# A change to a kernel

A Trainium2 kernel in Tile for eight cores. Each change is traced through the code before it is run; then its result is given, and at the end why.

## The reference

~~~python
import numpy as np
import jax
import jax.numpy as jnp
def _softmax(x, axis=-1):
    return jax.nn.softmax(x, axis=axis)
def _gelu(x):
    return jax.nn.gelu(x, approximate=True)
def _silu(x):
    return jax.nn.silu(x)
def _sigmoid(x):
    return jax.nn.sigmoid(x)
def _layernorm(x, axis=-1, eps=1e-05):
    m = jnp.mean(x, axis=axis, keepdims=True)
    v = jnp.var(x, axis=axis, keepdims=True)
    return (x - m) / jnp.sqrt(v + eps)
def _scatter_add(tgt, idx, src, axis=0):
    return tgt.at[idx].add(src)
def _segment_sum(src, seg, n):
    return jax.ops.segment_sum(src, seg, n)
kernel_name = 'mk_flamingo_gated_d1_seqx_r8_78bc29'
def setup_float32(seed: int=0):
    np.random.seed(seed)
    _w = jnp.asarray
    def _rec_inputs():
        import jax
        import jax.numpy as jnp
        _rk = jax.random.key(0)
        x = -0.000125 + 0.9999 * jax.random.normal(jax.random.fold_in(_rk, 1), (4, 512, 128), jnp.float32)
        _lenS = 512 - jax.random.randint(jax.random.fold_in(_rk, 7), (4,), 0, max(1, 512 // 4) + 1, jnp.int32)
        _lenS2 = 77 - jax.random.randint(jax.random.fold_in(_rk, 8), (4,), 0, max(1, 77 // 4) + 1, jnp.int32)
        _ctx_768P = jax.random.normal(jax.random.fold_in(_rk, 11), (4, 16, 96), jnp.float32)
        _ctx_768c = jax.random.dirichlet(jax.random.fold_in(_rk, 511), 0.3 * jnp.ones((16,), jnp.float32), (4, 77))
        _ctx_768t = jnp.einsum('bsk,bkd->bsd', _ctx_768c, _ctx_768P)
        _ctx_768t = _ctx_768t * jax.lax.rsqrt(jnp.mean(jnp.square(_ctx_768t)) + 1e-12) * 0.953939
        ctx_768 = 0.00272024 + 0.999456 * (_ctx_768t + 0.3 * jax.random.normal(jax.random.fold_in(_rk, 611), (4, 77, 96), jnp.float32))
        _g = jax.random.normal(jax.random.fold_in(_rk, 9001), (2, 1), jnp.float32)
        _g = jnp.sign(_g) * jnp.maximum(jnp.abs(_g), 1.0) + (_g == 0) * 1.0
        g_xattn = _g[0]
        g_ffn = _g[1]
        return (x, ctx_768, g_xattn, g_ffn)
    x, ctx_768, g_xattn, g_ffn = _rec_inputs()
    def _L0_xattn_setup():
        import jax, jax.numpy as jnp
        import numpy as np
        QUERY_DIM = 128
        CONTEXT_DIM = 96
        HEADS = 8
        DIM_HEAD = 64
        INNER = HEADS * DIM_HEAD
        key = jax.random.key(0)
        ks = jax.random.split(key, 7)
        B, S, L = (8, 512, 77)
        x = jax.random.normal(ks[0], (B, S, QUERY_DIM), dtype=jnp.float32)
        context = jax.random.normal(ks[1], (B, L, CONTEXT_DIM), dtype=jnp.float32)
        Wq = jax.random.normal(ks[2], (QUERY_DIM, INNER), dtype=jnp.float32) * QUERY_DIM ** (-0.5)
        Wk = jax.random.normal(ks[3], (CONTEXT_DIM, INNER), dtype=jnp.float32) * CONTEXT_DIM ** (-0.5)
        Wv = jax.random.normal(ks[4], (CONTEXT_DIM, INNER), dtype=jnp.float32) * CONTEXT_DIM ** (-0.5)
        Wo = jax.random.normal(ks[5], (INNER, QUERY_DIM), dtype=jnp.float32) * INNER ** (-0.5)
        bo = jax.random.normal(ks[6], (QUERY_DIM,), dtype=jnp.float32) * 0.01
        return {'x': x, 'context': context, 'Wq': Wq, 'Wk': Wk, 'Wv': Wv, 'Wo': Wo, 'bo': bo}
    _L0_xattn_all = _L0_xattn_setup()
    _L0_xattn_in = {k: v for k, v in _L0_xattn_all.items() if k in ('Wq', 'Wk', 'Wv', 'Wo', 'bo')}
    del _L0_xattn_all
    def _L0_ffn_setup():
        import jax, jax.numpy as jnp
        import numpy as np
        B, S, D, E, F = (2, 256, 128, 8, 512)
        key = jax.random.key(0)
        ks = jax.random.split(key, 4)
        return {'hidden_states': jax.random.normal(ks[0], (B, S, D), dtype=jnp.float32), 'Wr': jax.random.normal(ks[1], (D, E), dtype=jnp.float32) * (1.0 / np.sqrt(D)), 'W1': jax.random.normal(ks[2], (E, D, F), dtype=jnp.float32) * (1.0 / np.sqrt(D)), 'b1': jnp.zeros((E, F), dtype=jnp.float32), 'W2': jax.random.normal(ks[3], (E, F, D), dtype=jnp.float32) * (1.0 / np.sqrt(F)), 'b2': jnp.zeros((E, D), dtype=jnp.float32)}
    _L0_ffn_all = _L0_ffn_setup()
    _L0_ffn_in = {k: v for k, v in _L0_ffn_all.items() if k in ('Wr', 'W1', 'b1', 'W2', 'b2')}
    del _L0_ffn_all
    return {'x': x, 'ctx_768': ctx_768, 'g_xattn': g_xattn, 'g_ffn': g_ffn, 'L0_xattn_Wq': _L0_xattn_in['Wq'], 'L0_xattn_Wk': _L0_xattn_in['Wk'], 'L0_xattn_Wv': _L0_xattn_in['Wv'], 'L0_xattn_Wo': _L0_xattn_in['Wo'], 'L0_xattn_bo': _L0_xattn_in['bo'], 'L0_ffn_Wr': _L0_ffn_in['Wr'], 'L0_ffn_W1': _L0_ffn_in['W1'], 'L0_ffn_b1': _L0_ffn_in['b1'], 'L0_ffn_W2': _L0_ffn_in['W2'], 'L0_ffn_b2': _L0_ffn_in['b2']}
def reference_float32(x, ctx_768, g_xattn, g_ffn, L0_xattn_Wq, L0_xattn_Wk, L0_xattn_Wv, L0_xattn_Wo, L0_xattn_bo, L0_ffn_Wr, L0_ffn_W1, L0_ffn_b1, L0_ffn_W2, L0_ffn_b2):
    import jax
    import jax.numpy as jnp
    def _L0_xattn_ref(x, context, Wq, Wk, Wv, Wo, bo):
        import jax, jax.numpy as jnp
        import numpy as np
        QUERY_DIM = 128
        CONTEXT_DIM = 96
        HEADS = 8
        DIM_HEAD = 64
        INNER = HEADS * DIM_HEAD
        B, S, _ = x.shape
        L = context.shape[1]
        scale = DIM_HEAD ** (-0.5)
        q = (x @ Wq).reshape(B, S, HEADS, DIM_HEAD).transpose(0, 2, 1, 3)
        k = (context @ Wk).reshape(B, L, HEADS, DIM_HEAD).transpose(0, 2, 1, 3)
        v = (context @ Wv).reshape(B, L, HEADS, DIM_HEAD).transpose(0, 2, 1, 3)
        attn = jnp.einsum('bhsd,bhld->bhsl', q, k) * scale
        attn = jax.nn.softmax(attn, axis=-1)
        out = jnp.einsum('bhsl,bhld->bhsd', attn, v)
        out = out.transpose(0, 2, 1, 3).reshape(B, S, INNER)
        return out @ Wo + bo
    def _L0_ffn_ref(hidden_states, Wr, W1, b1, W2, b2):
        import jax, jax.numpy as jnp
        import numpy as np
        B, S, D, E, F = (2, 256, 128, 8, 512)
        b, s, d = hidden_states.shape
        e = Wr.shape[1]
        x = hidden_states.reshape(b * s, d)
        router_logits = x @ Wr
        router_probs = jax.nn.softmax(router_logits, axis=-1)
        expert_idx = jnp.argmax(router_probs, axis=-1)
        p_max = jnp.max(router_probs, axis=-1, keepdims=True)
        def expert_mlp(w1, bb1, w2, bb2):
            h = jax.nn.gelu(x @ w1 + bb1, approximate=False)
            return h @ w2 + bb2
        outs = jax.vmap(expert_mlp)(W1, b1, W2, b2)
        onehot = jax.nn.one_hot(expert_idx, e, dtype=x.dtype)
        next_states = jnp.einsum('te,etd->td', onehot, outs)
        out = p_max * next_states
        return out.reshape(b, s, d)
    x = x + jnp.tanh(g_xattn[0]) * _L0_xattn_ref(_layernorm(x, axis=-1), ctx_768, L0_xattn_Wq, L0_xattn_Wk, L0_xattn_Wv, L0_xattn_Wo, L0_xattn_bo)
    x = x + jnp.tanh(g_ffn[0]) * _L0_ffn_ref(_layernorm(x, axis=-1), L0_ffn_Wr, L0_ffn_W1, L0_ffn_b1, L0_ffn_W2, L0_ffn_b2)
    return x
_drawn_inputs = setup_float32
def setup_float32(seed=0):
    import zlib
    import numpy as np
    out = dict(_drawn_inputs(seed))
    spreads = {'L0_ffn_b1': (0.0, 0.354), 'L0_ffn_b2': (0.0, 0.1)}
    factors = {'L0_xattn_bo': 3.489}
    for name, (base, spread) in spreads.items():
        noise = np.random.default_rng([zlib.crc32(name.encode()), seed]).standard_normal(out[name].shape)
        drawn = base * np.exp(spread * noise) if base else spread * noise
        out[name] = jnp.asarray(drawn.astype(out[name].dtype))
    for name, factor in factors.items():
        out[name] = (out[name] * factor).astype(out[name].dtype)
    return out
def setup_inputs():
    return {k: jnp.asarray(v).astype(jnp.bfloat16) for k, v in setup_float32(0).items()}
def reference(**inputs):
    out = reference_float32(**{k: v.astype(jnp.float32) for k, v in inputs.items()})
    return jax.tree.map(lambda v: v.astype(jnp.bfloat16), out)
~~~

## The kernel

This version passes the check below.

~~~python
from concourse import bass, mybir
from concourse.replica_groups import get_cc_xor_peer_info
BF = mybir.dt.bfloat16
F32 = mybir.dt.float32
U32 = mybir.dt.uint32
AF = mybir.ActivationFunctionType
ALU = mybir.AluOpType
AX = mybir.AxisListType
EPS = 1e-5
def input_shard_spec():
    return {
        "x": (("core_a", "core_b"), "hbm", None),
        "ctx_768": (("core_a", "core_b"), None, None),
    }
def kernel(tc, ins, outs):
    nc = tc.nc
    ins = {k: v[tuple(slice(None) for _ in v.shape)] for k, v in ins.items()}
    out = outs[0][:, :, :]
    pe, dve, act, pool, sp = nc.tensor, nc.vector, nc.scalar, nc.gpsimd, nc.sync
    with (
        nc.allow_low_precision(reason="softmax max and reciprocal feed bf16 matmuls"),
        tc.sbuf_pool(name="sb", bufs=1) as sb,
        tc.psum_pool(name="ps", bufs=7) as pp,
        tc.psum_pool(name="dm", bufs=1) as dp,
        tc.manual_schedule(),
    ):
        def S(name, shape, dt=BF):
            return sb.tile(shape, dt, name=name)
        def PS(name, shape, dt=F32):
            return pp.tile(shape, dt, name=name, tag="ps")
        gath = S("gath", [64, 2, 8, 2, 128])
        mine = [S("mine0", [128, 128]), S("mine1", [128, 128])]
        ctx = S("ctx", [77, 96])
        x = S("x", [128, 2, 128])
        wq = S("wq", [128, 512])
        wk = S("wk", [96, 512])
        wv = S("wv", [96, 512])
        wox = S("wox", [128, 4, 136])
        wr = S("wr", [128, 8])
        gx = S("gx", [128, 1])
        gf = S("gf", [128, 1])
        boE = S("boE", [128, 128])
        w1 = S("w1", [128, 8, 512])
        w2 = S("w2", [128, 8, 4, 128])
        b1 = S("b1", [128, 2, 512])
        b2 = S("b2", [128, 128])
        ident = S("ident", [128, 128])
        zro = S("zro", [128, 256])
        hv = S("hv", [128, 640])
        hsel = S("hsel", [128, 640])
        htv = S("htv", [128, 5, 9], F32)
        hselT = S("hselT", [128, 5, 9])
        iot = S("iot", [128, 8], F32)
        tcon = S("tcon", [128, 8, 128])
        vtbd = S("vtbd", [128, 1128])
        ktbd = S("ktbd", [128, 4, 154])
        asb = S("asb", [128, 640])
        mt = S("mt", [128, 2, 128])
        rz = S("rz", [128, 2, 128])
        oh = S("oh", [128, 2, 128])
        e0 = S("e0", [128, 128])
        cen = S("cen", [128, 128])
        iw = S("iw", [128, 136])
        cwl = S("cwl", [128, 8])
        mhalf = S("mhalf", [128, 2], F32)
        tgx = S("tgx", [128, 1], F32)
        tgf = S("tgf", [128, 1], F32)
        junk = S("junk", [128, 2], F32)
        wT = dp.tile([128, 512], F32, name="wT")
        def flip(in_, slot):
            o = wT[:, 256 + slot * 128:384 + slot * 128]
            pe.matmul(o, lhsT=in_, rhs=ident[:], start=True, stop=True)
            return o
        def dm(n):
            for _ in range(n):
                pe.matmul(wT[:, 0:256], lhsT=zro[:, 0:128], rhs=zro[:], start=True, stop=True)
        sp.dma_start(out=ctx[:], in_=ins["ctx_768"][0])
        act.dma_start(out=wk[:], in_=ins["L0_xattn_Wk"])
        xv = ins["x"].rearrange("b (t p) d -> p (b t) d", t=2)
        sp.dma_start(out=x[:, 0, :], in_=xv[:, 0, :])
        act.dma_start(out=wq[:], in_=ins["L0_xattn_Wq"])
        sp.dma_start(out=x[:, 1, :], in_=xv[:, 1, :])
        sp.dma_start(out=wv[:], in_=ins["L0_xattn_Wv"])
        sp.dma_start(out=wox[:, :, 0:128], in_=ins["L0_xattn_Wo"].rearrange("(j p) n -> p j n", p=128))
        sp.dma_start(out=gx[:], in_=ins["g_xattn"].partition_broadcast(128))
        sp.dma_start(out=wr[:], in_=ins["L0_ffn_Wr"])
        pool.memset(ident[:], 1.0)
        pool.affine_select(out=ident[:], in_=ident[:], pattern=[[-1, 128]], compare_op=ALU.is_equal, fill=0.0, base=0, channel_multiplier=1)
        pool.iota(hv[:], [[1, 640]], base=-38, channel_multiplier=-77, allow_small_or_imprecise_dtypes=True)
        pool.iota(htv[:], [[128, 5], [-77, 9]], base=-38, channel_multiplier=1, allow_small_or_imprecise_dtypes=True)
        pool.memset(mhalf[:], -0.5)
        pool.iota(iot[:], [[1, 8]], base=0, channel_multiplier=0, allow_small_or_imprecise_dtypes=True)
        pool.memset(b1[:], 0.0)
        dve.memset(zro[:], 0.0)
        act.activation(out=junk[:, 0:1], in_=zro[:, 0:1], func=AF.Tanh)
        dve.memset(ktbd[:], 0.0)
        dve.memset(boE[:], 0.0)
        dve.memset(b2[:], 0.0)
        dve.memset(vtbd[:], 0.0)
        dve.tensor_tensor(out=hv[:], in0=hv[:], in1=hv[:], op=ALU.mult)
        dve.tensor_scalar(out=hsel[:], in0=hv[:], scalar1=1480.0, scalar2=None, op0=ALU.is_le)
        sp.dma_start(out=boE[:, 0:1], in_=ins["L0_xattn_bo"].unsqueeze(1))
        sp.dma_start(out=gf[:], in_=ins["g_ffn"].partition_broadcast(128))
        sp.dma_start(out=w1[:], in_=ins["L0_ffn_W1"].rearrange("e d f -> d e f"))
        sp.dma_start(out=b2[0:8, :], in_=ins["L0_ffn_b2"])
        sp.dma_start(out=b1[0:4, 0, :], in_=ins["L0_ffn_b1"][0:4])
        sp.dma_start(out=b1[4:8, 1, :], in_=ins["L0_ffn_b1"][4:8])
        sp.dma_start(out=w2[:], in_=ins["L0_ffn_W2"].rearrange("e (p c) d -> p e c d", c=4))
        st = S("st", [128, 2, 6], F32)
        mv = S("mv", [128, 2, 2], F32)
        rs = S("rs", [128, 2], F32)
        xn = S("xn", [128, 2, 128])
        xT = S("xT", [128, 2, 128])
        xnT = S("xnT", [128, 2, 128])
        ctxT = S("ctxT", [96, 77])
        wqT = S("wqT", [128, 4, 128])
        woT = S("woT", [128, 4, 128])
        bsb = S("bsb", [128, 5, 136])
        box = S("box", [128, 136])
        dm(9)
        pct = PS("pct", [96, 77], BF)
        pe.transpose(pct[:], ctx[:], ident[0:77, 0:77])
        dve.tensor_copy(out=ctxT[:], in_=pct[:])
        dve.tensor_tensor(out=htv[:], in0=htv[:], in1=htv[:], op=ALU.mult)
        dm(2)
        pk = PS("pk", [128, 4, 77])
        for j in range(4):
            pe.matmul(pk[:, j, :], lhsT=wk[:, j * 128:(j + 1) * 128], rhs=ctxT[:], start=True, stop=True)
        act.copy(out=ktbd[64:128, :, 77:154], in_=pk[64:128])
        act.copy(out=ktbd[0:64, :, 0:77], in_=pk[0:64])
        for t in range(2):
            dve.bn_stats(out=st[:, t, :], in_=x[:, t, :])
            if t == 0:
                dve.tensor_scalar(out=hselT[:], in0=htv[:], scalar1=1480.0, scalar2=None, op0=ALU.is_le)
            else:
                dve.memset(rz[:], 0.0)
            dve.bn_aggr(out=mv[:, t, :], in_=st[:, t, :])
            if t == 0:
                dve.tensor_scalar(out=cen[:], in0=ident[:], scalar1=-1.0 / 128, scalar2=None, op0=ALU.add)
            else:
                dve.memset(e0[:], 0.0)
            dve.tensor_scalar(out=rs[:, t:t + 1], in0=mv[:, t, 1:2], scalar1=EPS, scalar2=None, op0=ALU.add)
            pool.tensor_tensor(out=rs[:, t:t + 1], in0=rs[:, t:t + 1], in1=mhalf[:, 0:1], op=ALU.pow)
        px = PS("px", [128, 2, 128], BF)
        for t in range(2):
            pe.transpose(px[:, t, :], x[:, t, :], ident[:])
        dm(1)
        for h in range(2):
            pwq = PS(f"pwq{h}", [128, 2, 128], BF)
            for j in range(2):
                pe.transpose(pwq[:, j, :], wq[:, (2 * h + j) * 128:(2 * h + j + 1) * 128], ident[:])
            if h:
                act.copy(out=wqT[:, 2:4, :], in_=pwq[:])
            else:
                dve.tensor_copy(out=wqT[:, 0:2, :], in_=pwq[:])
        dve.tensor_scalar(out=xn[:, 0, :], in0=x[:, 0, :], scalar1=mv[:, 0, 0:1], scalar2=rs[:, 0:1], op0=ALU.subtract, op1=ALU.mult)
        pool.tensor_scalar(out=xn[:, 1, :], in0=x[:, 1, :], scalar1=mv[:, 1, 0:1], scalar2=rs[:, 1:2], op0=ALU.subtract, op1=ALU.mult)
        pv = PS("pv", [128, 4, 77])
        for j in range(4):
            pe.matmul(pv[:, j, :], lhsT=wv[:, j * 128:(j + 1) * 128], rhs=ctxT[:], start=True, stop=True)
        pas = [PS("pa0", [128, 308]), PS("pa1", [128, 308])]
        def amat(half):
            for jj in range(2):
                j = half * 2 + jj
                pe.matmul(pas[half][:, jj * 154:(jj + 1) * 154], lhsT=wqT[:, j, :], rhs=ktbd[:, j, :], start=True, stop=True)
            act.copy(out=asb[:, half * 308:half * 308 + 308], in_=pas[half][:])
        amat(0)
        pxn = [PS("pxn0", [128, 128], BF), PS("pxn1", [128, 128], BF)]
        pe.transpose(pxn[0][:], xn[:, 0, :], ident[:])
        amat(1)
        dve.memset(mt[:], 0.0)
        dve.tensor_copy(out=iw[:, 0:128], in_=ident[:])
        dve.memset(asb[:, 616:640], 0.0)
        dve.tensor_copy(out=xnT[:, 0, :], in_=pxn[0][:])
        pwo = PS("pwo", [128, 4, 128], BF)
        for j in range(4):
            pe.transpose(pwo[:, j, :], wox[:, j, 0:128], ident[:])
        act.copy(out=woT[:], in_=pwo[:])
        pcw = PS("pcw", [128, 8])
        pe.matmul(pcw[:], lhsT=cen[:], rhs=wr[:], start=True, stop=True)
        act.copy(out=iw[:, 128:136], in_=pcw[:])
        for t in range(2):
            dve.tensor_copy(out=xT[:, t, :].rearrange("p (s q) -> p q s", s=2), in_=px[:, t, :].rearrange("p (q s) -> p q s", s=2))
        dve.memset(e0[0:1, :], 1.0)
        grp = [(0, 2), (2, 5)]
        PT = [S("PT0", [128, 5, 128]), S("PT1", [128, 5, 128])]
        Pn = [S("Pn0", [128, 5, 128]), S("Pn1", [128, 5, 128])]
        mtT = [S("mtT0", [128, 128]), S("mtT1", [128, 128])]
        rzT = [S("rzT0", [128, 128]), S("rzT1", [128, 128])]
        po = [None, None]
        pS = [[None, None], [None, None]]
        pmt = [None, None]
        pT = [[None, None], [None, None]]
        pU = [[None, None], [None, None]]
        def score(t, h):
            p = pS[t][h] = PS(f"pS{t}{h}", [128, 308])
            pe.matmul(p[:], lhsT=xnT[:, t, :], rhs=asb[:, h * 308:(h + 1) * 308], start=True, stop=True)
        def smax(t, h):
            dve.tensor_reduce(out=mt[:, t, h * 4:(h + 1) * 4], in_=pS[t][h][:].rearrange("p (a l) -> p a l", l=77), axis=AX.X, op=ALU.max)
        def maxT(t):
            pmt[t] = PS(f"pmt{t}", [128, 128], BF)
            pe.transpose(pmt[t][:], mt[:, t, :], ident[:])
        def maxTs(t):
            dve.tensor_scalar(out=mtT[t][:], in0=pmt[t][:], scalar1=-1.0, scalar2=None, op0=ALU.mult)
        def scoreT(t, g):
            c0, c1 = grp[g]
            p = pT[t][g] = PS(f"pT{t}{g}", [128, 3, 128])
            for c in range(c0, c1):
                pe.matmul(p[:, c - c0, :], lhsT=asb[:, c * 128:(c + 1) * 128], rhs=xnT[:, t, :], start=True, stop=False)
                pe.matmul(p[:, c - c0, :], lhsT=hsel[:, c * 128:(c + 1) * 128], rhs=mtT[t][:], start=False, stop=True)
        def sexp(t, g):
            c0, c1 = grp[g]
            act.activation(out=PT[t][:, c0:c1, :], in_=pT[t][g][:, 0:c1 - c0, :], func=AF.Exp, scale=0.125)
        pbs = {}
        def bmat(cs):
            pb = pbs[cs] = PS(f"pb{cs[0]}", [128, 3, 136])
            for i, c in enumerate(cs):
                js = [j for j in range(4) if j * 154 < (c + 1) * 128 and (j + 1) * 154 > c * 128]
                for j in js:
                    o = j * 256 + (c - j * 154 // 128) * 128
                    pe.matmul(pb[:, i, :], lhsT=vtbd[:, o:o + 128], rhs=wox[:, j, :], start=j == js[0], stop=j == js[-1])
        def bev(cs):
            n = len(cs)
            act.activation(out=bsb[:, cs[0]:cs[0] + n, :], in_=pbs[cs][:, 0:n, :], func=AF.Copy, scale=tgx[:])
        def sums(t):
            pZ = PS(f"pZ{t}", [128, 9])
            for c in range(5):
                pe.matmul(pZ[:], lhsT=PT[t][:, c, :], rhs=hselT[:, c, :], start=c == 0, stop=c == 4)
            dve.reciprocal(out=rz[:, t, 0:9], in_=pZ[:])
        def sumsT(t):
            pzt = PS(f"pzt{t}", [128, 128], BF)
            pe.transpose(pzt[:], rz[:, t, :], ident[:])
            if t:
                act.copy(out=rzT[t][:], in_=pzt[:])
            else:
                dve.tensor_copy(out=rzT[t][:], in_=pzt[:])
        def outx(t):
            p = po[t] = PS(f"po{t}", [128, 512])
            pe.matmul(p[:, 0:136], lhsT=xT[:, t, :], rhs=iw[:], start=True, stop=False)
            pe.matmul(p[:, 128:136], lhsT=xT[:, t, :], rhs=cwl[:], start=False, stop=False)
            pe.matmul(p[:, 0:136], lhsT=e0[:], rhs=box[:], start=False, stop=False)
        def bcast(t, g):
            c0, c1 = grp[g]
            p = pU[t][g] = PS(f"pU{t}{g}", [128, 3, 128])
            for c in range(c0, c1):
                pe.matmul(p[:, c - c0, :], lhsT=hsel[:, c * 128:(c + 1) * 128], rhs=rzT[t][:], start=True, stop=True)
        def norm(t, g):
            c0, c1 = grp[g]
            dve.tensor_tensor(
                out=Pn[t][:, c0:c1, :].rearrange("p c (s q) -> p c q s", s=2),
                in0=PT[t][:, c0:c1, :].rearrange("p c (q s) -> p c q s", s=2),
                in1=pU[t][g][:, 0:c1 - c0, :].rearrange("p c (q s) -> p c q s", s=2),
                op=ALU.mult,
            )
        def outp(t, g):
            c0, c1 = grp[g]
            for c in range(c0, c1):
                pe.matmul(po[t][:, 0:136], lhsT=Pn[t][:, c, :], rhs=bsb[:, c, :], start=False, stop=c == 4)
        vview = vtbd[:].rearrange("p (j q) -> p j q", q=282)
        act.copy(out=vview[0:64, :, 0:77], in_=pv[0:64])
        act.copy(out=vview[64:128, :, 77:154], in_=pv[64:128])
        score(0, 0)
        score(0, 1)
        smax(0, 0)
        pe.transpose(pxn[1][:], xn[:, 1, :], ident[:])
        act.copy(out=xnT[:, 1, :], in_=pxn[1][:])
        pww = PS("pww", [128, 4, 8])
        for j in range(4):
            pe.matmul(pww[:, j, :], lhsT=woT[:, j, :], rhs=iw[:, 128:136], start=True, stop=True)
        act.copy(out=wox[:, :, 128:136], in_=pww[:])
        act.activation(out=tgx[:], in_=gx[:], func=AF.Tanh)
        smax(0, 1)
        maxT(0)
        maxTs(0)
        score(1, 0)
        score(1, 1)
        smax(1, 0)
        scoreT(0, 0)
        sexp(0, 0)
        scoreT(0, 1)
        sexp(0, 1)
        smax(1, 1)
        bmat((0, 1, 2))
        bev((0, 1, 2))
        maxT(1)
        maxTs(1)
        dve.tensor_tensor(out=cwl[:], in0=pcw[:], in1=iw[:, 128:136], op=ALU.subtract)
        sums(0)
        bmat((3, 4))
        scoreT(1, 0)
        sexp(1, 0)
        sumsT(0)
        bev((3, 4))
        scoreT(1, 1)
        sexp(1, 1)
        pbo = PS("pbo", [128, 136])
        pe.matmul(pbo[:], lhsT=boE[:], rhs=iw[:], start=True, stop=True)
        act.activation(out=box[:], in_=pbo[:], func=AF.Copy, scale=tgx[:])
        dve.memset(oh[:], 0.0)
        bcast(0, 0)
        norm(0, 0)
        bcast(0, 1)
        norm(0, 1)
        sums(1)
        outx(0)
        outp(0, 0)
        outp(0, 1)
        act.activation(out=tgf[:], in_=gf[:], func=AF.Tanh)
        pool.iota(tcon[:], [[1, 8], [0, 128]], base=0, channel_multiplier=0, allow_small_or_imprecise_dtypes=True)
        pool.affine_select(out=tcon[:], in_=tcon[:], pattern=[[0, 8], [-1, 128]], compare_op=ALU.is_equal, fill=-1.0, base=0, channel_multiplier=1)
        pool.memset(gath[:], 0.0)
        class T:
            pass
        R = [T(), T()]
        for t, r in enumerate(R):
            r.st = S(f"st2{t}", [128, 6], F32)
            r.mv = S(f"mv2{t}", [128, 2], F32)
            r.rs = S(f"rs2{t}", [128, 1], F32)
            r.mx = S(f"mx{t}", [128, 8], F32)
            r.ix = S(f"ix{t}", [128, 8], U32)
            r.ixf = S(f"ixf{t}", [128, 1], F32)
            r.D = S(f"D{t}", [128, 8, 128])
            r.xn2 = S(f"xn2{t}", [128, 128])
            r.ohT = S(f"ohT{t}", [128, 128])
            r.xe = S(f"xeT{t}", [128, 8, 128])
            r.nb = S(f"nb{t}", [128, 1], F32)
            r.pex = S(f"pex{t}", [128, 8], F32)
            r.sm = S(f"sm{t}", [128, 1], F32)
            r.w = S(f"wgt{t}", [128, 1], F32)
            r.o8 = S(f"o8{t}", [128, 4], F32)
            r.o4 = S(f"o4{t}", [128, 4], F32)
            r.acc = S(f"acc{t}", [128, 128], F32)
            r.g = [S(f"g{t}0", [128, 4, 128]), S(f"g{t}1", [128, 4, 128])]
        def route_a(t):
            r, p = R[t], po[t]
            lg = p[:, 128:136]
            dve.bn_stats(out=r.st[:], in_=p[:, 0:128])
            dve.max(out=r.mx[:], in_=lg)
            dve.bn_aggr(out=r.mv[:], in_=r.st[:])
            dve.max_index(out=r.ix[:], in_max=r.mx[:], in_values=lg)
            dve.tensor_scalar(out=r.rs[:], in0=r.mv[:, 1:2], scalar1=EPS, scalar2=None, op0=ALU.add)
            pool.tensor_tensor(out=r.rs[:], in0=r.rs[:], in1=mhalf[:, 0:1], op=ALU.pow)
            dve.tensor_copy(out=r.ixf[:], in_=r.ix[:, 0:1])
        def route_b(t):
            r, p = R[t], po[t]
            dve.tensor_scalar(out=r.D[:], in0=tcon[:], scalar1=r.ixf[:], scalar2=None, op0=ALU.is_equal)
            dve.tensor_scalar(out=r.xn2[:], in0=p[:, 0:128], scalar1=r.mv[:, 0:1], scalar2=r.rs[:], op0=ALU.subtract, op1=ALU.mult)
            dve.tensor_scalar(out=oh[:, t, 0:8], in0=iot[:], scalar1=r.ixf[:], scalar2=None, op0=ALU.is_equal)
        def spread(t):
            r = R[t]
            copy = dve.tensor_copy if t else act.copy
            for k, (e0_, e1_) in enumerate(((0, 2), (2, 4), (4, 8))):
                pX = PS(f"pX{t}{k}", [128, e1_ - e0_, 128])
                pe.matmul(pX[:], lhsT=r.xn2[:], rhs=r.D[:, e0_:e1_, :], start=True, stop=True)
                copy(out=r.xe[:, e0_:e1_, :], in_=pX[:])
                if k == 0:
                    r.poh = flip(oh[:, t, :], t)
                    copy(out=r.ohT[:], in_=r.poh)
        def weight(t):
            r = R[t]
            dve.reciprocal(out=r.w[:], in_=r.sm[:])
            pool.tensor_tensor(out=r.o8[:], in0=oh[:, t, 0:4], in1=oh[:, t, 4:8], op=ALU.add)
            pool.tensor_tensor(out=r.w[:], in0=r.w[:], in1=tgf[:], op=ALU.mult)
            pool.tensor_scalar(out=r.o4[:], in0=r.o8[:], scalar1=r.w[:], scalar2=None, op0=ALU.mult)
        def up(t, g, f0=0, f1=4):
            r = R[t]
            if f0 == 0:
                r.pH = PS(f"pH{t}{g}", [128, 4, 128])
            for fc in range(f0, f1):
                for e in range(4 * g, 4 * g + 4):
                    pe.matmul(r.pH[:, fc, :], lhsT=w1[:, e, fc::4], rhs=r.xe[:, e, :], start=e == 4 * g, stop=False)
                pe.matmul(r.pH[:, fc, :], lhsT=b1[:, g, fc::4], rhs=r.ohT[:], start=False, stop=True)
            return r.pH
        def gelu(t, g, pH):
            for h in range(2):
                act.activation(out=R[t].g[g][:, 2 * h:2 * h + 2, :], in_=pH[:, 2 * h:2 * h + 2, :], func=AF.Gelu)
        def bias2(t):
            r = R[t]
            pe.matmul(po[t][:, 256:384], lhsT=r.ohT[:], rhs=b2[:], start=True, stop=True)
            dve.scalar_tensor_tensor(out=r.acc[:], in0=po[t][:, 256:384], scalar=r.w[:], in1=r.acc[:], op0=ALU.mult, op1=ALU.add)
        def pexp(t):
            r = R[t]
            dve.tensor_scalar(out=r.nb[:], in0=r.mx[:, 0:1], scalar1=r.rs[:], scalar2=-1.0, op0=ALU.mult, op1=ALU.mult)
            act.activation(out=r.pex[:], in_=po[t][:, 128:136], func=AF.Exp, scale=r.rs[:], bias=r.nb[:], accum_out=r.sm[:])
        def down(t):
            r = R[t]
            for i in range(4):
                pY = PS(f"pY{t}{i}", [128, 128])
                for k in range(8):
                    g, fc = k // 4, k % 4
                    pe.matmul(pY[:], lhsT=r.g[g][:, fc, :], rhs=w2[:, 4 * g + i, fc, :], start=k == 0, stop=k == 7)
                dve.scalar_tensor_tensor(out=mine[t][:] if i == 3 else r.acc[:], in0=pY[:], scalar=r.o4[:, i:i + 1], in1=r.acc[:], op0=ALU.mult, op1=ALU.add)
        route_a(0)
        sumsT(1)
        bcast(1, 0)
        bcast(1, 1)
        outx(1)
        dm(4)
        route_b(0)
        spread(0)
        norm(1, 0)
        norm(1, 1)
        up(0, 0, 0, 1)
        pexp(0)
        outp(1, 0)
        outp(1, 1)
        h00 = up(0, 0, 1, 4)
        act.copy(out=R[0].acc[:], in_=po[0][:, 0:128])
        route_a(1)
        weight(0)
        route_b(1)
        h01 = up(0, 1)
        pexp(1)
        act.activation(out=junk[:, 1:2], in_=R[1].sm[:], func=AF.Gelu)
        spread(1)
        weight(1)
        gelu(0, 0, h00)
        gelu(0, 1, h01)
        bias2(0)
        h10 = up(1, 0)
        act.copy(out=R[1].acc[:], in_=po[1][:, 0:128])
        gelu(1, 0, h10)
        h11 = up(1, 1)
        gelu(1, 1, h11)
        bias2(1)
        down(0)
        down(1)
        o = out.rearrange("b (h t q s) d -> q t (b h) s d", t=2, q=64, s=2)
        first_a = act.partition_id() == 0
        first_s = sp.partition_id() == 0
        with tc.collective(replica_groups=[list(range(8))], shared_outs=[gath[:]], sems=2) as cc:
            for t in range(2):
                recv = cc.sems[t]
                for arm in tc.SwitchCoreId([mybir.EngineType.Pool], n=128):
                    r = arm.logical % 8
                    if r:
                        p = get_cc_xor_peer_info(arm.logical, r, node_id_4=arm.node_id_4)
                        for k in range(2):
                            cc.remote_dma(gath[:, t, r, k], mine[t][64 * k:64 * k + 64, :], remote_sem=recv, pid=p.peer_pid, routing_id=p.peer_routing_id, dma_engine_mask=p.peer_dma_mask)
                    else:
                        if t == 0:
                            cc.wait_entry_barrier(synchronizes=[gath[:]])
                        n = 0
                        for q in range(1, 8):
                            n += get_cc_xor_peer_info(arm.logical + q, q, node_id_4=arm.node_id_4).peer_dma_mask.bit_count()
                        cc.wait_inc(recv, 2 * n, acquire=[gath[:, t]])
                for k in range(2):
                    act.dma_start(out=o[:, t, 0, k, :], in_=mine[t][64 * k:64 * k + 64, :], cond=first_a)
                sp.dma_start(out=o[:, t, 1:8], in_=gath[:, t, 1:8], cond=first_s)
~~~

## The check

Each version is built for the chip and then run in the instruction-level simulator with its race detector on. The run must end, and the outputs must be finite and agree with the reference within bounds. A version can fail by a data race, a semaphore race, a deadlock, NaN or inf, wrong values, a read of memory that it has not written, or a refusal by the build. The simulator fills memory that was never written with NaN and refuses most reads of bytes that still belong to an earlier tile. Tile gives a tile its slot at its first write; tiles of one tag take their slots in the order in which the code first writes them, while other ready work may be reordered; a deadlock over slots is found when the kernel is built.

## Change 1, to the kernel above

~~~diff
--- before.py
+++ after.py
@@ -106,11 +106,16 @@
         sp.dma_start(out=b1[0:4, 0, :], in_=ins["L0_ffn_b1"][0:4])
         sp.dma_start(out=b1[4:8, 1, :], in_=ins["L0_ffn_b1"][4:8])
         sp.dma_start(out=w2[:], in_=ins["L0_ffn_W2"].rearrange("e (p c) d -> p e c d", c=4))
-        st = S("st", [128, 2, 6], F32)
+        st = S("st", [128, 2, 9], F32)
         mv = S("mv", [128, 2, 2], F32)
         rs = S("rs", [128, 2], F32)
         xn = S("xn", [128, 2, 128])
+        st2 = S("st2", [128, 2, 9], F32)
+        for q in (st, st2):
+            pool.memset(q[:, :, 6:8], 0.0)
+            pool.memset(q[:, :, 8:9], 128 * EPS)
         xT = S("xT", [128, 2, 128])
+        rzE = S("rzE", [128, 640])
         xnT = S("xnT", [128, 2, 128])
         ctxT = S("ctxT", [96, 77])
         wqT = S("wqT", [128, 4, 128])
@@ -129,22 +134,19 @@
         act.copy(out=ktbd[64:128, :, 77:154], in_=pk[64:128])
         act.copy(out=ktbd[0:64, :, 0:77], in_=pk[0:64])
         for t in range(2):
-            dve.bn_stats(out=st[:, t, :], in_=x[:, t, :])
+            dve.bn_stats(out=st[:, t, 0:6], in_=x[:, t, :])
             if t == 0:
                 dve.tensor_scalar(out=hselT[:], in0=htv[:], scalar1=1480.0, scalar2=None, op0=ALU.is_le)
             else:
                 dve.memset(rz[:], 0.0)
+                dve.memset(oh[:], 0.0)
             dve.bn_aggr(out=mv[:, t, :], in_=st[:, t, :])
             if t == 0:
                 dve.tensor_scalar(out=cen[:], in0=ident[:], scalar1=-1.0 / 128, scalar2=None, op0=ALU.add)
             else:
                 dve.memset(e0[:], 0.0)
-            dve.tensor_scalar(out=rs[:, t:t + 1], in0=mv[:, t, 1:2], scalar1=EPS, scalar2=None, op0=ALU.add)
-            pool.tensor_tensor(out=rs[:, t:t + 1], in0=rs[:, t:t + 1], in1=mhalf[:, 0:1], op=ALU.pow)
-        px = PS("px", [128, 2, 128], BF)
-        for t in range(2):
-            pe.transpose(px[:, t, :], x[:, t, :], ident[:])
-        dm(1)
+            pool.tensor_tensor(out=rs[:, t:t + 1], in0=mv[:, t, 1:2], in1=mhalf[:, 0:1], op=ALU.pow)
+        dm(2)
         for h in range(2):
             pwq = PS(f"pwq{h}", [128, 2, 128], BF)
             for j in range(2):
@@ -155,6 +157,9 @@
                 dve.tensor_copy(out=wqT[:, 0:2, :], in_=pwq[:])
         dve.tensor_scalar(out=xn[:, 0, :], in0=x[:, 0, :], scalar1=mv[:, 0, 0:1], scalar2=rs[:, 0:1], op0=ALU.subtract, op1=ALU.mult)
         pool.tensor_scalar(out=xn[:, 1, :], in0=x[:, 1, :], scalar1=mv[:, 1, 0:1], scalar2=rs[:, 1:2], op0=ALU.subtract, op1=ALU.mult)
+        px = PS("px", [128, 2, 128], BF)
+        for t in range(2):
+            pe.transpose(px[:, t, :], x[:, t, :], ident[:])
         pv = PS("pv", [128, 4, 77])
         for j in range(4):
             pe.matmul(pv[:, j, :], lhsT=wv[:, j * 128:(j + 1) * 128], rhs=ctxT[:], start=True, stop=True)
@@ -182,6 +187,7 @@
         for t in range(2):
             dve.tensor_copy(out=xT[:, t, :].rearrange("p (s q) -> p q s", s=2), in_=px[:, t, :].rearrange("p (q s) -> p q s", s=2))
         dve.memset(e0[0:1, :], 1.0)
+        dve.memset(rzE[:, 616:640], 0.0)
         grp = [(0, 2), (2, 5)]
         PT = [S("PT0", [128, 5, 128]), S("PT1", [128, 5, 128])]
         Pn = [S("Pn0", [128, 5, 128]), S("Pn1", [128, 5, 128])]
@@ -202,12 +208,15 @@
             pe.transpose(pmt[t][:], mt[:, t, :], ident[:])
         def maxTs(t):
             dve.tensor_scalar(out=mtT[t][:], in0=pmt[t][:], scalar1=-1.0, scalar2=None, op0=ALU.mult)
-        def scoreT(t, g):
+        def scoreA(t, g):
             c0, c1 = grp[g]
             p = pT[t][g] = PS(f"pT{t}{g}", [128, 3, 128])
             for c in range(c0, c1):
-                pe.matmul(p[:, c - c0, :], lhsT=asb[:, c * 128:(c + 1) * 128], rhs=xnT[:, t, :], start=True, stop=False)
-                pe.matmul(p[:, c - c0, :], lhsT=hsel[:, c * 128:(c + 1) * 128], rhs=mtT[t][:], start=False, stop=True)
+                pe.matmul(p[:, c - c0, :], lhsT=asb[:, c * 128:(c + 1) * 128], rhs=xnT[:, t, :], start=True, stop=False, skip_group_check=True)
+        def scoreT(t, g):
+            c0, c1 = grp[g]
+            for c in range(c0, c1):
+                pe.matmul(pT[t][g][:, c - c0, :], lhsT=hsel[:, c * 128:(c + 1) * 128], rhs=mtT[t][:], start=False, stop=True, skip_group_check=True)
         def sexp(t, g):
             c0, c1 = grp[g]
             act.activation(out=PT[t][:, c0:c1, :], in_=pT[t][g][:, 0:c1 - c0, :], func=AF.Exp, scale=0.125)
@@ -228,12 +237,12 @@
                 pe.matmul(pZ[:], lhsT=PT[t][:, c, :], rhs=hselT[:, c, :], start=c == 0, stop=c == 4)
             dve.reciprocal(out=rz[:, t, 0:9], in_=pZ[:])
         def sumsT(t):
+            if t == 0:
+                dve.tensor_copy(out=rzE[:, 0:616].rearrange("p (h l) -> p h l", l=77), in_=rz[:, 0, 0:8].unsqueeze(2).broadcast_to([128, 8, 77]))
+                return
             pzt = PS(f"pzt{t}", [128, 128], BF)
             pe.transpose(pzt[:], rz[:, t, :], ident[:])
-            if t:
-                act.copy(out=rzT[t][:], in_=pzt[:])
-            else:
-                dve.tensor_copy(out=rzT[t][:], in_=pzt[:])
+            act.copy(out=rzT[t][:], in_=pzt[:])
         def outx(t):
             p = po[t] = PS(f"po{t}", [128, 512])
             pe.matmul(p[:, 0:136], lhsT=xT[:, t, :], rhs=iw[:], start=True, stop=False)
@@ -243,7 +252,10 @@
             c0, c1 = grp[g]
             p = pU[t][g] = PS(f"pU{t}{g}", [128, 3, 128])
             for c in range(c0, c1):
-                pe.matmul(p[:, c - c0, :], lhsT=hsel[:, c * 128:(c + 1) * 128], rhs=rzT[t][:], start=True, stop=True)
+                if t == 0:
+                    pe.matmul(p[:, c - c0, :], lhsT=rzE[:, c * 128:(c + 1) * 128], rhs=ident[:], start=True, stop=True)
+                else:
+                    pe.matmul(p[:, c - c0, :], lhsT=hsel[:, c * 128:(c + 1) * 128], rhs=rzT[t][:], start=True, stop=True)
         def norm(t, g):
             c0, c1 = grp[g]
             dve.tensor_tensor(
@@ -257,22 +269,24 @@
             for c in range(c0, c1):
                 pe.matmul(po[t][:, 0:136], lhsT=Pn[t][:, c, :], rhs=bsb[:, c, :], start=False, stop=c == 4)
         vview = vtbd[:].rearrange("p (j q) -> p j q", q=282)
-        act.copy(out=vview[0:64, :, 0:77], in_=pv[0:64])
-        act.copy(out=vview[64:128, :, 77:154], in_=pv[64:128])
         score(0, 0)
         score(0, 1)
         smax(0, 0)
         pe.transpose(pxn[1][:], xn[:, 1, :], ident[:])
         act.copy(out=xnT[:, 1, :], in_=pxn[1][:])
+        act.copy(out=vview[0:64, :, 0:77], in_=pv[0:64])
+        act.copy(out=vview[64:128, :, 77:154], in_=pv[64:128])
+        scoreA(0, 0)
+        scoreA(0, 1)
         pww = PS("pww", [128, 4, 8])
         for j in range(4):
             pe.matmul(pww[:, j, :], lhsT=woT[:, j, :], rhs=iw[:, 128:136], start=True, stop=True)
         act.copy(out=wox[:, :, 128:136], in_=pww[:])
         act.activation(out=tgx[:], in_=gx[:], func=AF.Tanh)
         smax(0, 1)
+        score(1, 0)
         maxT(0)
         maxTs(0)
-        score(1, 0)
         score(1, 1)
         smax(1, 0)
         scoreT(0, 0)
@@ -280,23 +294,24 @@
         scoreT(0, 1)
         sexp(0, 1)
         smax(1, 1)
+        scoreA(1, 0)
+        scoreA(1, 1)
         bmat((0, 1, 2))
         bev((0, 1, 2))
         maxT(1)
         maxTs(1)
+        sums(0)
+        sumsT(0)
         dve.tensor_tensor(out=cwl[:], in0=pcw[:], in1=iw[:, 128:136], op=ALU.subtract)
-        sums(0)
-        bmat((3, 4))
         scoreT(1, 0)
         sexp(1, 0)
-        sumsT(0)
-        bev((3, 4))
         scoreT(1, 1)
         sexp(1, 1)
+        bmat((3, 4))
+        bev((3, 4))
         pbo = PS("pbo", [128, 136])
         pe.matmul(pbo[:], lhsT=boE[:], rhs=iw[:], start=True, stop=True)
         act.activation(out=box[:], in_=pbo[:], func=AF.Copy, scale=tgx[:])
-        dve.memset(oh[:], 0.0)
         bcast(0, 0)
         norm(0, 0)
         bcast(0, 1)
@@ -308,12 +323,12 @@
         act.activation(out=tgf[:], in_=gf[:], func=AF.Tanh)
         pool.iota(tcon[:], [[1, 8], [0, 128]], base=0, channel_multiplier=0, allow_small_or_imprecise_dtypes=True)
         pool.affine_select(out=tcon[:], in_=tcon[:], pattern=[[0, 8], [-1, 128]], compare_op=ALU.is_equal, fill=-1.0, base=0, channel_multiplier=1)
-        pool.memset(gath[:], 0.0)
+        pool.memset(gath[:, 1], 0.0)
         class T:
             pass
         R = [T(), T()]
         for t, r in enumerate(R):
-            r.st = S(f"st2{t}", [128, 6], F32)
+            r.st = st2[:, t, :]
             r.mv = S(f"mv2{t}", [128, 2], F32)
             r.rs = S(f"rs2{t}", [128, 1], F32)
             r.mx = S(f"mx{t}", [128, 8], F32)
@@ -334,12 +349,11 @@
         def route_a(t):
             r, p = R[t], po[t]
             lg = p[:, 128:136]
-            dve.bn_stats(out=r.st[:], in_=p[:, 0:128])
             dve.max(out=r.mx[:], in_=lg)
-            dve.bn_aggr(out=r.mv[:], in_=r.st[:])
+            dve.bn_stats(out=r.st[:, 0:6], in_=p[:, 0:128])
             dve.max_index(out=r.ix[:], in_max=r.mx[:], in_values=lg)
-            dve.tensor_scalar(out=r.rs[:], in0=r.mv[:, 1:2], scalar1=EPS, scalar2=None, op0=ALU.add)
-            pool.tensor_tensor(out=r.rs[:], in0=r.rs[:], in1=mhalf[:, 0:1], op=ALU.pow)
+            dve.bn_aggr(out=r.mv[:], in_=r.st)
+            pool.tensor_tensor(out=r.rs[:], in0=r.mv[:, 1:2], in1=mhalf[:, 0:1], op=ALU.pow)
             dve.tensor_copy(out=r.ixf[:], in_=r.ix[:, 0:1])
         def route_b(t):
             r, p = R[t], po[t]
@@ -444,6 +458,8 @@
                         for q in range(1, 8):
                             n += get_cc_xor_peer_info(arm.logical + q, q, node_id_4=arm.node_id_4).peer_dma_mask.bit_count()
                         cc.wait_inc(recv, 2 * n, acquire=[gath[:, t]])
+                only = {} if t else {"cond": first_a}
                 for k in range(2):
-                    act.dma_start(out=o[:, t, 0, k, :], in_=mine[t][64 * k:64 * k + 64, :], cond=first_a)
-                sp.dma_start(out=o[:, t, 1:8], in_=gath[:, t, 1:8], cond=first_s)
+                    act.dma_start(out=o[:, t, 0, k, :], in_=mine[t][64 * k:64 * k + 64, :], **only)
+                only = {} if t else {"cond": first_s}
+                sp.dma_start(out=o[:, t, 1:8], in_=gath[:, t, 1:8], **only)
~~~

### Trace

1. Hunks in order.
   - `st` widens to 9 floats. New `st2` [128,2,9] F32 and `rzE` [128,640] BF appear. `pool.memset` fills columns 6:8 with 0 and column 8 with `128 * EPS`.
   - `bn_stats` writes 0:6, the EPS add is gone, and `pool` pow reads `mv`. The `oh` memset moves early and `px` moves behind `pwq`.
   - `rzE[:, 616:640]` is zeroed.
   - `scoreT` is split into `scoreA` (asb matmuls) and `scoreT` (hsel matmuls), both on `pT`, tag "ps", with `skip_group_check=True`.
   - `sumsT(0)` and `bcast(0, ·)` go through `rzE` and `ident`.
   - Call order: the `vview` copies, `score(1,0)`, `sums(0)`, `bmat((3,4))` and the `scoreA` calls move.
   - `gath` memset covers only `gath[:, 1]`. `r.st` becomes a view of `st2`, and `route_a` is reordered.
   - The stores for t=1 lose `cond`.

2. Statistics. Are all nine floats written before `bn_aggr` reads `st[:, t, :]`? Columns 0:6 come from `bn_stats(out=st[:, t, 0:6])` and 6:9 from the two memsets in `for q in (st, st2)`. The same loop covers `st2`, which `r.st = st2[:, t, :]` uses. Read as a triple of count, mean and count times variance, (0, 0, 128·EPS) adds no count and no mean, and adds EPS to the variance over 128 elements. That stands in for the removed add. The Trainium skill does not state the layout of these statistics. EPS is 1e-5 beside a variance near 1, so a different weighting of the third field would hardly move the result. The pow operands `mv` and `mhalf` lie in SBUF, which GpSimd may read.

3. `px` and slots. The pool has seven slots, and the `dm` pool takes the eighth bank. In code order, `pv` now lives until the moved `vview` copies and `pcw` until `cwl`.
   - At `pxn[1]`: pv, pcw, pS01, pxn1, which is 4 (pS00 was freed by `smax(0,0)`).
   - After `scoreA(0,·)`: pcw, pS01, pT00, pT01. With `pww` that is 5.
   - After `smax(0,1)` and `score(1,0)`: pcw, pT00, pT01, pS10. `pmt0` makes 5, and after its evacuation `pS11` makes 5 again.
   - After `sexp(0,1)` and `smax(1,1)` only pcw remains. pT10 and pT11 make 3, then each of pb0, pmt1 and pZ0 makes 4.
   
   The count never reaches 7, and each freeing reader stands earlier in the code than the write needing its slot. Could fixed rotation make `pS10` wait on `pcw`? The earlier version would have put `pS11` seven places after `pcw`, with `cwl` waiting behind `smax(1, 1)`; it passed, so slots are not taken by fixed rotation. No cycle appears.

4. `scoreA` and `scoreT`. Each `pT` tile is [128, 3, 128] F32, 1536 bytes, thus one bank. Group 0 has c = 0, 1 and group 1 has c = 2, 3, 4. Before, each chunk ran start then accumulate to its end before the next chunk's start. Now, by hand for `scoreA(0, 1)`:
   - c=2: `start=True, stop=False` on columns 0:128. The bank's bits are cleared, then set on 0:128.
   - c=3: `start=True` on columns 128:256. What happens to the bits of 0:128?
   - c=4: `start=True` on columns 256:384.
   
   The PSUM page of the Trainium skill says a first matmul clears the written bits of the whole 2 KiB bank across the quadrants it writes, while leaving the data. The output covers all 128 partitions, so all four quadrants are cleared each time. After c=4 only columns 256:384 have their bits set.

5. Then `scoreT(0, 1)` issues `hsel` matmuls with `start=False`:
   - c=2: bits are clear on 0:128, so the matmul overwrites; `asb·xnT` is lost and the columns hold only -max.
   - c=3: the same on 128:256.
   - c=4: bits are set, so the add is right.
   
   Group 0: c=0 is overwritten and c=1 is right. Tile t=1 repeats this through `scoreA(1, 0)` and `scoreA(1, 1)`. Does any intervening matmul into the bank restore the bits? Between them come `pww`, `score`, `maxT`, `bmat` and `sums`, which write other tiles in other banks. Does `skip_group_check=True` change anything on the chip? Its name concerns a check of groups; the flags printed are still `start=True` for each chunk. The same page names exactly this case, two open groups in one bank both starting, as losing the first partial sum with no error.

6. Effect. `sexp` gives `exp(-0.125·max)` for every key in chunks 0, 2 and 3: a constant per head and query, with no score in it. Head 0 (columns 0:77) lies wholly in chunk 0, so its attention becomes uniform; heads 4 and 5 (308:462) lie in chunks 2 and 3, also uniform. Heads 1 and 6 mix true and constant weights. `sums` divides by the same wrong weights, so rows still sum to one and stay finite. The attention output is scaled by tanh of a gate of magnitude at least 1, so at least about 0.76. The router argmax then reads the altered stream, and some tokens change expert. The error is far above bf16 rounding.

7. `rzE`. Are bytes 0:640 written before `bcast(0, ·)`? Columns 0:616 come from the broadcast copy in `sumsT(0)`, and 616:640 from the memset. The product `rzE[q, col]` with `ident` gives [col, q], the reciprocal of head col//77. The pad becomes 0 in place of `rz[8]`, with finite factors. This closes.

8. `oh` is zeroed earlier, and its next writer is `route_b`. `sums(0)` follows `sexp(0, 0)` and `sexp(0, 1)`, which together wrote all of `PT0`. `bmat((3, 4))` follows `wox` and `vview`. These close.

9. `gath[:, 0]` without memset: the only reads are `gath[:, t, 1:8]`; on core 0 slots 1 to 7 of both t are filled by `remote_dma` from seven peers and acquired by `wait_inc`, and on the other cores the t=0 store is skipped by `cond=first_s`. Slot 0 is not read. Closed on the printed lines.

10. Stores for t=1 on all cores: would core 3 damage the result? On core 0 slot r holds the data of core r and the other cores receive nothing, so only core 0 stores the slots correctly. Is `out` one buffer for all cores? The kernel gathers everything into core 0's SBUF before storing, which fits a separate `out` per core, and the earlier version left the other seven unwritten. The allocation of `out` is not printed, so this remains a small open risk, later than step 5.

11. Ranking. The overwritten partial scores of steps 4 and 5 occur on every schedule and on every core; the unconditional store is only a possibility. No NaN arises: the exponents are bounded by the row maxima. The forecast is finite output that differs from the reference.

Verdict before the run: it gives wrong values (chance of passing: 7 in 100).

### Result

The version gave wrong values.

~~~text
AssertionError: relative error 1.425481e-01 > 2e-2
assert 0.14254809021748938 < 0.02
~~~

## Trying a fix

Steps 4 and 5 found it: every `start=True` in `scoreA` clears the bits its bank's earlier chunks still need, so 1.425481e-01 exceeds 2e-2. The repair starts only chunk `c0`; later chunks overwrite where bits are clear, and `scoreT` adds. No other split group restarts its bank.

~~~diff
--- before.py
+++ after.py
@@ -213,5 +213,5 @@
             p = pT[t][g] = PS(f"pT{t}{g}", [128, 3, 128])
             for c in range(c0, c1):
-                pe.matmul(p[:, c - c0, :], lhsT=asb[:, c * 128:(c + 1) * 128], rhs=xnT[:, t, :], start=True, stop=False, skip_group_check=True)
+                pe.matmul(p[:, c - c0, :], lhsT=asb[:, c * 128:(c + 1) * 128], rhs=xnT[:, t, :], start=c == c0, stop=False, skip_group_check=True)
         def scoreT(t, g):
             c0, c1 = grp[g]
~~~

Chunk `c0` clears the whole bank once; the other one or two chunks write disjoint columns with clear bits, so all are set when `scoreT` adds. Bank count and tile order stay the same. The new risk is a refusal of a `start=False` matmul on columns not yet written. The unconditional t=1 stores and the EPS triple could still hide a second fault, but both look sound. Chance of passing: 88 in 100.

The patched version passed the check.

The run confirms that one `start=True` per `pT` bank mends the values; it did not test each other hunk alone, and the patched version was not run on a chip. The patch cures the fault and gives up no part of the change. "every `start=True` in `scoreA` clears the bits its bank's earlier chunks still need" is too wide: the start of chunk `c0` has no earlier chunk in its group, and only the later starts did harm.

## Why change 1 failed

The rule that decides the case is in the Trainium skill's PSUM page: a first matmul clears the written bits of the whole 2 KiB bank over its quadrants, and a later matmul without the flag overwrites where a bit is clear. Before the change, each chunk's `hsel` matmul followed its `asb` matmul at once, ahead of the next start in that bank. A trn2 chip would be harmed too: the page measures this loss, with no error raised.

The trace in hindsight. Steps 4 and 5 decided it and hold.

One sentence of step 6 falls short. "Heads 1 and 6 mix true and constant weights" leaves out head 3, whose columns 231:308 span the correct chunk 1 and the lost chunk 2. The mixed heads are 1, 3 and 6. Heads 0, 4 and 5 are flat, and heads 2 and 7 keep their scores. The slot counts of step 3 hold on recount. In step 7, "bytes 0:640" should read columns 0:640, since each element of `rzE` takes two bytes; the coverage it argues for holds.

Step 2 rested on a reading of the statistics layout, and step 10 on the unprinted allocation of `out`. The patched version keeps the nine-float statistics, `rzE`, the partial `gath` memset and the unconditional t=1 stores, and it passed. Together they therefore stay within the check's bounds, and the risk of step 10 did not show. The run tested none of them alone, and an error in the weight of EPS could be too small to see.

To carry over. When a change splits accumulation so that several column groups of one PSUM bank are open together, write out the written bits after each `start=True`. While such groups are open together, only the first matmul issued among them in that bank and quadrant may carry the flag. A new start there is safe once every earlier group has added its last product.
